# A change to a kernel

A Trainium2 kernel in raw Bass. Each change is traced through the code before it is run; then its result is given, and at the end why.

## The inputs

From the reference program:

~~~python
kernel_name = 'mk_xattn_seq_d2_seqx_r8_e36e69'
~~~

The reference program's inputs, by name, type and shape:

~~~text
x: float32 [64, 128, 128]
ctx_1024: float32 [64, 77, 128]
mask_Bx1xSxS2_fk0: float32 [64, 1, 128, 77]
L0_xattn_Wq: float32 [128, 128]
L0_xattn_bq: float32 [128]
L0_xattn_Wk: float32 [128, 128]
L0_xattn_bk: float32 [128]
L0_xattn_Wv: float32 [128, 128]
L0_xattn_bv: float32 [128]
L0_xattn_Wo: float32 [128, 128]
L0_xattn_bo: float32 [128]
L0_xattn_gamma: float32 [128]
L0_xattn_beta: float32 [128]
L1_xattn_attn_norm_w: float32 [128]
L1_xattn_to_qkv_w: float32 [128, 3072]
L1_xattn_to_out_w: float32 [1024, 128]
L1_xattn_persist_mem: float32 [16, 16, 64]
L1_xattn_mem_pool_norm_w: float32 [128]
L1_xattn_to_mem_tokens_w: float32 [128, 128]
L1_xattn_ff_norm_w: float32 [128]
L1_xattn_ff_w1: float32 [128, 682]
L1_xattn_ff_b1: float32 [682]
L1_xattn_ff_w2: float32 [341, 128]
L1_xattn_ff_b2: float32 [128]
~~~

## The kernel

This version passes the check below. Parts that the changes do not touch are left out, as marked.

~~~python
from contextlib import ExitStack
from functools import partial
import numpy as np
import concourse.bass as bass
from concourse import mybir
ALU = mybir.AluOpType
ACT = mybir.ActivationFunctionType
F32 = mybir.dt.float32
BF16 = mybir.dt.bfloat16
AX_X = mybir.AxisListType.X
B, S, D = 64, 128, 128
S2 = 77
H = 16
HD0 = D // H
DH = 64
INNER = H * DH
PAIRS = H // 2
SEG = 64
NSEG = S // SEG
NPM, NM = 16, 16
PRE = 1 + NPM
KEYS = SEG + PRE
VW = DH + 1
PVN = 96
DFF = 341
FCH = 3
FROWS = [128, 128, DFF - 256]
LN_EPS, RMS_EPS = 1e-5, 1.1920929e-07
CLAMP = 50.0
BANK = 512
NEG = -1e30
QK = ("q0", "k0", "q1", "k1")
def banks(ctx, nc, psum, stage, first_bank, n_banks, tasks):
    names = [t[0] for t in tasks]
    fills = [ctx.enter_context(nc.semaphore(f"{stage}_bank{first_bank + n}_filled")) for n in range(n_banks)]
    def at(task):
        return psum[:, first_bank + names.index(task) % n_banks, :]
    def fill(task):
        return fills[names.index(task) % n_banks]
    def is_filled(task, seq):
        n = names.index(task)
        uses = len(range(n % n_banks, len(names), n_banks))
        return fill(task), seq * uses + (n // n_banks + 1)
    def is_free(task, seq):
        n = names.index(task)
        if n >= n_banks:
            _, read, k, per_seq = tasks[n - n_banks]
            return read, seq * per_seq + k
        _, read, k, per_seq = tasks[max(range(n, len(names), n_banks))]
        return read, 0 if first(seq) else seq * per_seq + (k - per_seq)
    return at, fill, is_filled, is_free
def steps(semaphore, *names):
    return semaphore, lambda name, seq: seq * len(names) + (names.index(name) + 1)
def wait(eng, signal_count):
    signal, count = signal_count
    if not (isinstance(count, int) and count <= 0):
        eng.wait_ge(signal, count)
def passed(eng, signal):
    eng.sem_inc(signal, 1)
def first(seq):
    return isinstance(seq, int) and seq == 0
def build(nc, x, ctx_in, mask, Wq, bq, Wk, bk, Wv, bv, Wo, bo, gamma, beta, attn_norm_w, to_qkv_w,
          to_out_w, persist_mem, mem_pool_norm_w, to_mem_tokens_w, ff_norm_w, ff_w1, ff_b1, ff_w2, ff_b2,
          c_ident, c_rope, c_headmask, c_causal, c_shift, c_select, c_stack, out):
    with ExitStack() as ctx:
        def sb(name, shape, dt=F32):
            return ctx.enter_context(nc.sbuf_tensor(name, shape, dt))
        def sem(name):
            return ctx.enter_context(nc.semaphore(name))
        psum = ctx.enter_context(nc.psum_tensor("psum", [128, 8, BANK], F32))
        memv_dram = nc.dram_tensor("memv_dram", (B, INNER), F32, kind="Internal").ap()
# ... lines 72 to 75 left out
        w1 = sb("w1", [D, 2 * DFF])
        w2 = sb("w2", [128, FCH, D])
        cols = sb("cols", [128, 12])
        BQ, BK, NW, PW, FW = range(5)
        ff_bias = sb("ff_bias", [128, 2, FCH])
        half_bg = sb("half_bg", [128, FCH])
        bv_rep, bo_rep, ga_rep, be_rep, b2_rep = (sb(n, [128, D]) for n in ("bv_rep", "bo_rep", "ga_rep", "be_rep", "b2_rep"))
        ident = sb("ident", [128, 128])
# ... lines 84 to 99 left out
        VB = 4 * HD0 + 40
# ... lines 101 to 123 left out
        o = sb("o", [S, H, DH])
        oT = sb("oT", [128, PAIRS, S])
        x1 = sb("x1", [S, D])
        x1sq = sb("x1sq", [S, D])
        hn = sb("hn", [S, D])
        st1 = sb("st1", [S, 8])
        hnT = sb("hnT", [D, S])
        half_gate = sb("half_gate", [128, FCH, S])
        tanh_gate = sb("tanh_gate", [128, FCH, S])
        ug = sb("ug", [128, FCH, S])
        sT = sb("sT", [128, FCH, S])
        x1b = sb("x1b", [S, D])
        out_sb = sb("out_sb", [S, D])
# ... lines 137 to 173 left out
        xnT_ready = sem("xnT_ready")
        rope_ready = sem("rope_ready")
        rot_ready = sem("rot_ready")
        qk_ready = sem("qk_ready")
        memk_ready = sem("memk_ready")
        memv_in = sem("memv_in")
        v_ready = sem("v_ready")
        max_ready = sem("max_ready")
        mt_ready = sem("mt_ready")
        shift_ready = sem("shift_ready")
        probs_ready = sem("probs_ready")
        o_ready = sem("o_ready")
        oT_ready = sem("oT_ready")
        x1_ready = sem("x1_ready")
        hn_ready = sem("hn_ready")
        self_step = sem("self_step")
        hnT_ready = sem("hnT_ready")
        x1b_ready = sem("x1b_ready")
        gate_ready = sem("gate_ready")
        sT_ready = sem("sT_ready")
        silu_ready = sem("silu_ready")
        out_ready = sem("out_ready")
        out_stored = sem("out_stored")
        cross_at, cross_fill, cross_filled, cross_free = banks(ctx, nc, psum, "cross", 0, 2, [
            ("inT", inT_ready, 1, 1), ("qkv", qkv0_ready, 1, 1), *[(f"score{t}", z_ready, t + 1, 4) for t in range(4)],
            ("pv0", c0T_ready, 1, 2), ("pv1", c0T_ready, 2, 2), ("wo", r_ready, 1, 1)])
        self_at, self_fill, self_filled, self_free = banks(ctx, nc, psum, "self", 2, 4, [
            ("xnT", xnT_ready, 1, 1), ("q0", rope_ready, 1, 4), ("k0", rope_ready, 2, 4), ("v0", v_ready, 1, 2),
            ("q1", rope_ready, 3, 4), ("k1", rope_ready, 4, 4), ("v1", v_ready, 2, 2),
            *[(f"{name}T", qk_ready, t + 1, 4) for t, name in enumerate(QK)], *[(f"max{t}", max_ready, t + 1, 4) for t in range(4)],
            *[(f"score{t}", probs_ready, t + 1, 4) for t in range(3)], ("shift", shift_ready, 1, 1), ("score3", probs_ready, 4, 4),
            *[(f"pv{t}", o_ready, t + 1, 4) for t in range(4)], ("oT0", oT_ready, 1, 2)])
        ff_at, ff_fill, ff_filled, ff_free = banks(ctx, nc, psum, "ff", 6, 2, [
            ("oT1", oT_ready, 2, 2), ("out", x1_ready, 1, 1), ("hnT", hnT_ready, 1, 1), ("gate", gate_ready, 1, 1), ("lin", sT_ready, 1, 1), ("down", out_ready, 1, 1)])
        cross_steps = steps(cross_step, "rden0", "rden1", "bn", "mean", "y")
        self_steps = steps(self_step, "hi", *[f"rden{t}" for t in range(4)])
        weight_loads = [
            (wq[:], Wq), (wk[:], Wk), (wv[:], Wv), (wo[:], Wo), (wqkv[:], to_qkv_w),
            (wout[:], to_out_w.rearrange("(c p) n -> p c n", p=128)), (wmem[:], to_mem_tokens_w), (w1[:], ff_w1),
            (w2[:, 0:2, :], ff_w2[0:256, :].rearrange("(c p) n -> p c n", p=128)), (w2[0:FROWS[2], 2, :], ff_w2[256:DFF, :]),
            (ident[:], c_ident), (rope[:], c_rope), (headmask[:], c_headmask),
            (stage2[:, 0:SEG], c_causal), (stage2[:, SEG:2 * SEG], c_stack), (stage2[:, 2 * SEG:3 * SEG], c_shift),
            (stage[:], c_select), (pm_sb[:].rearrange("n (h d) -> n h d", h=H), persist_mem.rearrange("h n d -> n h d")),
        ]
        weight_loads += [(cols[:, n:n + 1], v.rearrange("(p a) -> p a", a=1))
                         for n, v in ((BQ, bq), (BK, bk), (NW, attn_norm_w), (PW, mem_pool_norm_w), (FW, ff_norm_w))]
        for part in range(2):
            for c in range(FCH):
                lo = part * DFF + 128 * c
                weight_loads.append((ff_bias[0:FROWS[c], part, c:c + 1],
                                     ff_b1[lo:lo + FROWS[c]].rearrange("(p a) -> p a", a=1)))
        weight_loads += [(t[:], v.rearrange("(a n) -> a n", a=1).broadcast_to([128, D]))
                         for t, v in ((bv_rep, bv), (bo_rep, bo), (ga_rep, gamma), (be_rep, beta), (b2_rep, ff_b2))]
        WEIGHTS_IN = 16 * len(weight_loads)
        def columns(name):
            lo = INNER * (name[0] == "k") + BANK * int(name[1])
            return slice(lo, lo + BANK)
        block = ctx.enter_context(nc.Block())
        def pipeline(eng, body):
            body(0, None, None)
            body(1, 0, None)
            body(2, 1, 0)
            with eng.Fori(1, B - 2) as i:
                body(i + 2, i + 1, i)
            body(None, B - 1, B - 2)
            body(None, None, B - 1)
        @block.sync
        def _(sp):
            sp.dma_start(ctx_all[:], ctx_in.rearrange("b s d -> s b d")).then_inc(ctx_all_in, 16)
            for dst, src in weight_loads:
                sp.dma_start(dst, src).then_inc(w_in, 16)
            sp.wait_ge(zeros_set, 2)
            for s in range(NSEG):
                sp.dma_start(vall[s][SEG + 1:KEYS, 0:H * VW].rearrange("n (h w) -> n h w", h=H)[:, :, 0:DH],
                             persist_mem.rearrange("h n d -> n h d")).then_inc(pm_v_in, 16)
            sp.wait_ge(setup_act, 7)
            sp.dma_start(memv_dram, memv[:]).then_inc(memv_stored, 16)
            sp.wait_ge(memv_stored, 16)
            def body(c, a, f):
                if c is not None:
                    if not first(c):
                        wait(sp, cross_filled("inT", c - 1))
                        passed(sp, sp_passed)
                    wait(sp, (xb_ready, c))
                    passed(sp, sp_passed)
                    sp.dma_start(x_sb[:], x[bass.ds(c, 1), :, :].rearrange("b s d -> (b s) d")).then_inc(x_in, 16)
                    sp.dma_start(ctx_sb[:], ctx_in[bass.ds(c, 1), :, :].rearrange("b s d -> (b s) d")).then_inc(ctx_loaded, 16)
                    sp.dma_start(mask_sb[:], mask[bass.ds(c, 1), :, :, :].rearrange("b u s k -> (b u s) k")).then_inc(mask_in, 16)
                if a is not None:
                    if not first(a):
                        wait(sp, self_filled("pv3", a - 1))
                        passed(sp, sp_passed)
                    for s in range(NSEG):
                        sp.dma_start(vall[s][SEG:SEG + 1, 0:H * VW].rearrange("n (h w) -> n h w", h=H)[:, :, 0:DH],
                                     memv_dram[bass.ds(a, 1), :].rearrange("b (h d) -> b h d", h=H)).then_inc(memv_in, 16)
                if f is not None:
                    sp.wait_ge(out_ready, f + 1)
                    passed(sp, sp_passed)
                    sp.dma_start(out[bass.ds(f, 1), :, :].rearrange("b s d -> (b s) d"), out_sb[:]).then_inc(out_stored, 16)
            pipeline(sp, body)
            sp.wait_ge(out_stored, 16 * B)
        @block.gpsimd
        def _(pool):
            for t in (*vall, qpad, kpad, v0, mt, half_gate, tanh_gate):
                nc.gpsimd.memset(t[:], 0.0).then_inc(zeros_step, 1)
            pool.wait_ge(zeros_step, 8)
            nc.gpsimd.memset(ones[:], 1.0)
            nc.gpsimd.memset(nhalf[:], -0.5)
            nc.gpsimd.memset(v0[:, :, :, 4 * HD0:5 * HD0], 1.0)
            for s in range(NSEG):
                nc.gpsimd.memset(vall[s][:, 0:H * VW].rearrange("n (h w) -> n h w", h=H)[:, :, DH:VW], 1.0).then_inc(zeros_step, 1)
            pool.wait_ge(zeros_step, 10)
            for s in range(NSEG):
                mem_col = vall[s][SEG:SEG + 1, 0:H * VW].rearrange("n (h w) -> n h w", h=H)[:, :, DH:VW]
                nc.gpsimd.memset(mem_col, float(NM)).then_inc(zeros_set, 1)
            pool.wait_ge(w_in, WEIGHTS_IN)
            pool.wait_ge(setup_dve, 3)
            nc.gpsimd.tensor_tensor(pool_st[:, 2:3], pool_st[:, 1:2], nhalf[0:B, :], ALU.pow).then_inc(setup_pool, 1)
            pool.wait_ge(setup_act, 7)
            def body(c, a, f):
                if f is not None:
                    pool.wait_ge(ms1_ready, f + 1)
                    nc.gpsimd.tensor_tensor(st1[:, 2:3], st1[:, 0:1], nhalf[:], ALU.pow).then_inc(rms1_ready, 1)
                    pool.wait_ge(x1_ready, f + 1)
                    wait(pool, (out_ready, f))
                    nc.gpsimd.tensor_tensor(x1b[:], x1[:], b2_rep[:], ALU.add).then_inc(x1b_ready, 1)
                if a is not None:
                    pool.wait_ge(xn_ready, a + 1)
                    wait(pool, (x1_ready, a))
                    passed(pool, pool_passed)
                    nc.gpsimd.tensor_scalar(y_keep[:], y[:], 1.0, 0.0, ALU.mult, ALU.add).then_inc(ykeep_ready, 1)
                if c is not None:
                    pool.wait_ge(x_in, (c + 1) * 16)
                    wait(pool, (xn_ready, c))
                    nc.gpsimd.tensor_tensor(xb[:], x_sb[:], bo_rep[:], ALU.add).then_inc(xb_ready, 1)
                if a is not None:
                    if not first(a):
                        wait(pool, self_filled("score3", a - 1))
                    mk = memk[:, bass.ds(a, 1), :].rearrange("p b c -> p c b").unsqueeze(2).broadcast_to([128, PAIRS, NSEG, 1])
                    nc.gpsimd.tensor_copy(kall[:, :, :, SEG:SEG + 1], mk).then_inc(memk_ready, 1)
                    for t, name in enumerate(QK):
                        pool.wait_ge(rope_ready, a * 4 + (t + 1))
                        sl = columns(name)
                        nc.gpsimd.tensor_tensor(ra[:, sl], ra[:, sl], rb[:, sl], ALU.add).then_inc(rot_ready, 1)
                if c is not None:
                    pool.wait_ge(var0_ready, c + 1)
                    nc.gpsimd.tensor_tensor(st0[:, 3:4], st0[:, 2:3], nhalf[:], ALU.pow).then_inc(rstd0_ready, 1)
                    pool.wait_ge(ms0_ready, c + 1)
                    nc.gpsimd.tensor_tensor(st0[:, 6:7], st0[:, 4:5], nhalf[:], ALU.pow).then_inc(rms0_ready, 1)
            pipeline(pool, body)
        @block.scalar
        def _(act):
            copy = lambda out, in_, **k: nc.scalar.activation(out, in_, ACT.Copy, **k)
            bank = lambda n: psum[:, n, :]
            act.wait_ge(w_in, WEIGHTS_IN)
            for n in range(FCH):
                nc.scalar.mul(half_bg[0:FROWS[n], n:n + 1], ff_bias[0:FROWS[n], 1, n:n + 1], 0.5)
            act.wait_ge(setup_pe, 1)
            copy(pool_T[:], bank(0)[:, 0:B], scale=1.0 / S2).then_inc(setup_act, 1)
            act.wait_ge(setup_pe, 3)
            copy(pool_nT[:], bank(2)[:, 0:B], scale=cols[:, PW:PW + 1]).then_inc(setup_act, 1)
            act.wait_ge(setup_pe, 4)
            copy(memT[:], bank(3)[:, 0:B]).then_inc(setup_act, 1)
            act.wait_ge(setup_pe, 5)
            copy(memk[:].rearrange("p b c -> p c b"), bank(4).rearrange("p (c b) -> p c b", c=PAIRS)).then_inc(setup_act, 1)
            for t in range(2):
                copy(memv[:, BANK * t:BANK * (t + 1)], bank(5 + t)[0:B, :], scale=float(NM)).then_inc(setup_act, 1)
            pk = bank(7)[:, 0:PAIRS * NPM].rearrange("p (c n) -> p c n", c=PAIRS)
            for s in range(NSEG):
                last = copy(kall[:, :, s, SEG + 1:KEYS], pk)
            last.then_inc(setup_act, 1)
            act.wait_ge(zeros_set, 2)
            def body(c, a, f):
                def values(t):
                    wait(act, self_filled(f"v{t}", a))
                    for s in range(NSEG):
                        dst = vall[s][0:SEG, VW * 8 * t:VW * 8 * (t + 1)].rearrange("n (h w) -> n h w", h=8)[:, :, 0:DH]
                        last = copy(dst, self_at(f"v{t}")[SEG * s:SEG * (s + 1), :].rearrange("n (h d) -> n h d", h=8))
                    last.then_inc(v_ready, 1)
                def turned(name):
                    wait(act, self_filled(f"{name}T", a))
                    p, pairs = self_at(f"{name}T"), slice(4 * int(name[1]), 4 * int(name[1]) + 4)
                    if name[0] == "k":
                        last = copy(kall[:, pairs, :, 0:SEG], p.rearrange("p (c s j) -> p c s j", c=4, s=NSEG))
                    else:
                        for h in range(2):
                            rows = slice(DH * h, DH * (h + 1))
                            last = copy(qpad[rows, pairs, :, h, :], p[rows, :].rearrange("p (c s i) -> p c s i", c=4, s=NSEG))
                    last.then_inc(qk_ready, 1)
                def exp_cross(t):
                    act.wait_ge(clip_ready, c * 4 + (t + 1))
                    zt = z0[:, 4 * t:4 * t + 4, :]
                    nc.scalar.activation(zt, zt, ACT.Exp, scale=float(HD0) ** -0.5).then_inc(exp0_ready, 1)
                if a is not None:
                    wait(act, self_filled("xnT", a))
                    copy(xnT[:], self_at("xnT")[:, 0:S], scale=cols[:, NW:NW + 1]).then_inc(xnT_ready, 1)
                if c is not None:
                    wait(act, cross_filled("inT", c))
                    wait(act, (z_ready, c * 4))
                    p = cross_at("inT")
                    copy(xT[:], p[:, 0:S])
                    copy(ctxT[:], p[:, S:S + S2])
                    copy(wT[:], p[0:S2, 256:256 + S], scale=0.5, bias=0.5).then_inc(inT_ready, 1)
                if f is not None:
                    wait(act, ff_filled("oT1", f))
                    copy(oT[:, 4:8, :].rearrange("p c s -> p (c s)"), ff_at("oT1")).then_inc(oT_ready, 1)
                if a is not None:
                    values(0)
                if f is not None:
                    wait(act, ff_filled("hnT", f))
                    copy(hnT[:], ff_at("hnT")[:, 0:S], scale=cols[:, FW:FW + 1]).then_inc(hnT_ready, 1)
                if a is not None:
                    values(1)
                if f is not None:
                    wait(act, ff_filled("gate", f))
                    for n in range(FCH):
                        m = FROWS[n]
                        for dst, function in ((tanh_gate, ACT.Tanh), (half_gate, ACT.Identity)):
                            last = nc.scalar.activation(dst[0:m, n, :], ff_at("gate")[0:m, S * n:S * (n + 1)], function,
                                                        scale=0.5, bias=half_bg[0:m, n:n + 1])
                    last.then_inc(gate_ready, 1)
                if c is not None:
                    exp_cross(0)
                    exp_cross(1)
                    exp_cross(2)
                if a is not None:
                    turned("q0")
                if c is not None:
                    exp_cross(3)
                if a is not None:
                    turned("k0")
                    turned("q1")
                    turned("k1")
                    for t in range(4):
                        wait(act, self_filled(f"score{t}", a))
                        nc.scalar.activation(probs[:, 2 * t:2 * t + 2, :, :, :].rearrange("k c s h i -> k (c s h i)"),
                                             self_at(f"score{t}")[0:KEYS, :], ACT.Exp, scale=float(DH) ** -0.5).then_inc(probs_ready, 1)
                    wait(act, self_filled("oT0", a))
                    copy(oT[:, 0:4, :].rearrange("p c s -> p (c s)"), self_at("oT0")).then_inc(oT_ready, 1)
            pipeline(act, body)
        @block.vector
        def _(dve):
            V = nc.vector
            def then(ins, steps_of, name, seq):
                semaphore, done = steps_of
                ins.then_inc(semaphore, 1)
                wait(dve, (semaphore, done(name, seq)))
            dve.wait_ge(w_in, WEIGHTS_IN)
            V.tensor_copy(ident_b[:], ident[:])
            V.tensor_copy(causal_b[:], stage2[:, 0:SEG])
            V.tensor_copy(stack_b[:], stage2[:, SEG:2 * SEG])
            V.tensor_copy(shift_b[:], stage2[:, 2 * SEG:3 * SEG])
            V.tensor_copy(select_b[:].rearrange("p n k -> p (n k)"), stage[:]).then_inc(consts_cast, 1)
            dve.wait_ge(setup_pe, 2)
            V.tensor_copy(pool_n[:, 0, :], psum[0:B, 1, 0:D]).then_inc(setup_dve, 1)
            dve.wait_ge(setup_dve, 1)
            V.tensor_tensor_reduce(out=pool_n[:, 1, :], in0=pool_n[:, 0, :], in1=pool_n[:, 0, :], scale=1.0, scalar=0.0,
                                   op0=ALU.mult, op1=ALU.add, accum_out=pool_st[:, 0:1]).then_inc(setup_dve, 1)
            dve.wait_ge(setup_dve, 2)
            V.tensor_scalar(pool_st[:, 1:2], pool_st[:, 0:1], 1.0 / D, RMS_EPS, ALU.mult, ALU.add).then_inc(setup_dve, 1)
            dve.wait_ge(setup_pool, 1)
            V.tensor_scalar(pool_n[:, 2, :], pool_n[:, 0, :], pool_st[:, 2:3], None, ALU.mult).then_inc(setup_dve, 1)
            dve.wait_ge(zeros_set, 2)
            def body(c, a, f):
                def rotary(name):
                    wait(dve, self_filled(name, a))
                    sl = columns(name)
                    p = self_at(name).rearrange("n (h d) -> n h d", h=8)
                    V.tensor_tensor(ra[:, sl].rearrange("n (h d) -> n h d", h=8), p,
                                    rope[:, 0, :].unsqueeze(1).broadcast_to([S, 8, DH]), ALU.mult)
                    p = self_at(name).rearrange("n (h e t) -> n h e t", h=8, t=2)[:, :, :, ::-1]
                    V.tensor_tensor(rb[:, sl].rearrange("n (h e t) -> n h e t", h=8, t=2), p,
                                    rope[:, 1, :].rearrange("n (e t) -> n e t", t=2).unsqueeze(1).broadcast_to([S, 8, DH // 2, 2]),
                                    ALU.mult).then_inc(rope_ready, 1)
                def masked(t):
                    wait(dve, cross_filled(f"score{t}", c))
                    V.tensor_tensor(z0[:, 4 * t:4 * t + 4, :], cross_at(f"score{t}")[0:S2, :].rearrange("k (h q) -> k h q", h=4),
                                    wT[:].unsqueeze(1).broadcast_to([S2, 4, S]), ALU.mult).then_inc(z_ready, 1)
                def clamped(t):
                    lim = CLAMP * float(HD0) ** 0.5
                    zt = z0[:, 4 * t:4 * t + 4, :]
                    dve.wait_ge(z_ready, c * 4 + (t + 1))
                    passed(dve, dve_passed)
                    V.tensor_scalar(zt, zt, lim, -lim, ALU.min, ALU.max).then_inc(clip_ready, 1)
                def context_sums(t):
                    wait(dve, cross_filled(f"pv{t}", c))
                    V.reciprocal(rden0[:, t, :], cross_at(f"pv{t}")[:, 0:S]).then_inc(cross_step, 1)
                def context(t):
                    wait(dve, (cross_step, cross_steps[1](f"rden{t}", c)))
                    for half in (0, 64):
                        row = 64 * t + half // 2
                        last = V.tensor_tensor(c0T[row:row + 32, :], cross_at(f"pv{t}")[half:half + 32, 0:S],
                                               rden0[half + 32:half + 64, t, :], ALU.mult)
                    last.then_inc(c0T_ready, 1)
                def normalised(t):
                    wait(dve, self_filled(f"pv{t}", a))
                    p = self_at(f"pv{t}")[:, 0:4 * PVN].rearrange("n (h w) -> n h w", h=4)
                    then(V.reciprocal(rden1[:, 4 * t:4 * t + 4].unsqueeze(2), p[:, :, DH:VW]), self_steps, f"rden{t}", a)
                    V.tensor_tensor(o[:, 4 * t:4 * t + 4, :], p[:, :, 0:DH],
                                    rden1[:, 4 * t:4 * t + 4].unsqueeze(2).broadcast_to([S, 4, DH]), ALU.mult).then_inc(o_ready, 1)
                if f is not None:
                    wait(dve, ff_filled("out", f))
                    dve.wait_ge(ykeep_ready, f + 1)
                    wait(dve, (x1b_ready, f))
                    V.tensor_tensor(x1[:], ff_at("out")[:, 0:D], y_keep[:], ALU.add).then_inc(x1_ready, 1)
                    dve.wait_ge(x1_ready, f + 1)
                    V.tensor_tensor_reduce(out=x1sq[:], in0=x1[:], in1=x1[:], scale=1.0 / D, scalar=RMS_EPS, op0=ALU.mult, op1=ALU.add,
                                           accum_out=st1[:, 0:1]).then_inc(ms1_ready, 1)
                if a is not None:
                    rotary("q0")
                if f is not None:
                    if not first(f):
                        wait(dve, ff_filled("hnT", f - 1))
                    dve.wait_ge(rms1_ready, f + 1)
                    V.tensor_scalar(hn[:], x1[:], st1[:, 2:3], None, ALU.mult).then_inc(hn_ready, 1)
                if a is not None:
                    rotary("k0")
                if c is not None:
                    wait(dve, cross_filled("qkv", c))
                    p = cross_at("qkv")
                    V.tensor_scalar(q0T[:], p[:, 0:S], cols[:, BQ:BQ + 1], None, ALU.add)
                    V.scalar_tensor_tensor(out=kpad[:], in0=p[:, S:S + S2].unsqueeze(1).broadcast_to([D, H, S2]),
                                           scalar=cols[:, BK:BK + 1], in1=headmask[:].unsqueeze(2).broadcast_to([D, H, S2]),
                                           op0=ALU.add, op1=ALU.mult)
                    V.tensor_tensor(v0[:, :, :, 0:HD0], p[0:S2, 256:384].rearrange("k (g r d) -> k g r d", g=4, r=4),
                                    bv_rep[0:S2, :].rearrange("k (g r d) -> k g r d", g=4, r=4), ALU.add).then_inc(qkv0_ready, 1)
                if a is not None:
                    rotary("q1")
                    rotary("k1")
                if c is not None:
                    dve.wait_ge(inT_ready, c + 1)
                    masked(0)
                    masked(1)
                    clamped(0)
                if c is not None:
                    clamped(1)
                    masked(2)
                    clamped(2)
                    masked(3)
                    clamped(3)
                if f is not None:
                    dve.wait_ge(gate_ready, f + 1)
                    V.scalar_tensor_tensor(out=ug[:], in0=tanh_gate[:], scalar=1.0, in1=half_gate[:],
                                           op0=ALU.add, op1=ALU.mult).then_inc(silu_ready, 1)
                    wait(dve, ff_filled("lin", f))
                    dve.wait_ge(silu_ready, f + 1)
                    for n in range(FCH):
                        m = FROWS[n]
                        last = V.scalar_tensor_tensor(out=sT[0:m, n, :], in0=ff_at("lin")[0:m, S * n:S * (n + 1)],
                                                      scalar=ff_bias[0:m, 0, n:n + 1], in1=ug[0:m, n, :], op0=ALU.add, op1=ALU.mult)
                    last.then_inc(sT_ready, 1)
                if c is not None:
                    context_sums(0)
                    context_sums(1)
                if a is not None:
                    for t in range(4):
                        wait(dve, self_filled(f"max{t}", a))
                        V.reduce_max(mx[:, 4 * t:4 * t + 4], self_at(f"max{t}")[:, 0:4 * KEYS].rearrange("n (h k) -> n h k", h=4),
                                     AX_X).then_inc(max_ready, 1)
                    dve.wait_ge(max_ready, a * 4 + 4)
                    for s in range(NSEG):
# ... lines 535 to 545 left out
                if a is not None:
                    wait(dve, self_filled("shift", a))
                    V.tensor_copy(shift_b[0:64, :], self_at("shift")[0:64, 0:SEG]).then_inc(shift_ready, 1)
                if c is not None:
                    wait(dve, cross_filled("wo", c))
# ... lines 551 to 559 left out
                if f is not None:
                    wait(dve, ff_filled("down", f))
                    dve.wait_ge(x1b_ready, f + 1)
                    wait(dve, (out_stored, f * 16))
                    V.tensor_tensor(out_sb[:], ff_at("down")[:, 0:D], x1b[:], ALU.add).then_inc(out_ready, 1)
                if c is not None:
                    wait(dve, (ykeep_ready, c))
# ... lines 567 to 583 left out
            pipeline(dve, body)
        @block.tensor
        def _(pe):
            mm = partial(nc.tensor.matmul, start=True, stop=True, skip_group_check=True)
            bank = lambda n: psum[:, n, :]
            pe.wait_ge(ctx_all_in, 16)
            pe.wait_ge(zeros_set, 2)
            for b in range(B):
                last = mm(bank(0)[:, b:b + 1], ctx_all[:, b, :], ones[:])
            last.then_inc(setup_pe, 1)
            pe.wait_ge(w_in, WEIGHTS_IN)
            pe.wait_ge(setup_act, 1)
            nc.tensor.transpose(bank(1)[0:B, 0:D], pool_T[:], ident[:]).then_inc(setup_pe, 1)
            pe.wait_ge(setup_dve, 4)
            nc.tensor.transpose(bank(2)[:, 0:B], pool_n[:, 2, :], ident[0:B, 0:B]).then_inc(setup_pe, 1)
            pe.wait_ge(setup_act, 2)
            mm(bank(3)[:, 0:B], wmem[:], pool_nT[:]).then_inc(setup_pe, 1)
            pe.wait_ge(setup_act, 3)
            for n in range(PAIRS):
                mm(bank(4)[:, B * n:B * (n + 1)], wqkv[:, INNER + 128 * n:INNER + 128 * (n + 1)], memT[:])
            for t in range(2):
                mm(bank(5 + t)[0:B, :], memT[:], wqkv[:, 2 * INNER + BANK * t:2 * INNER + BANK * (t + 1)])
            for n in range(PAIRS):
                last = nc.tensor.transpose(bank(7)[:, NPM * n:NPM * (n + 1)], pm_sb[:, 128 * n:128 * (n + 1)], ident[0:NPM, 0:NPM])
            last.then_inc(setup_pe, 1)
            pe.wait_ge(setup_act, 7)
# ... lines 610 to 614 left out
            def body(c, a, f):
                def project(name):
                    lo = INNER * "qkv".index(name[0]) + BANK * int(name[1])
                    wait(pe, self_free(name, a))
                    mm(self_at(name), xnT[:], wqkv[:, lo:lo + BANK]).then_inc(self_fill(name), 1)
                def scores(t):
                    wait(pe, self_free(f"score{t}", a))
                    for n in range(4):
                        pair, s = 2 * t + n // 2, n % 2
                        mm(self_at(f"score{t}")[0:KEYS, 128 * n:128 * (n + 1)], kall[:, pair, s, :],
                           qpad[:, pair, s, :, :].rearrange("p h i -> p (h i)"), start=n == 0, stop=False)
                def less_maxima(t):
                    for n in range(4):
                        pair, s = 2 * t + n // 2, n % 2
                        p = self_at(f"score{t}")[0:KEYS, 128 * n:128 * (n + 1)]
                        for h in range(2):
                            last = mm(p[:, SEG * h:SEG * (h + 1)], select_b[:, (2 * pair + h) * NSEG + s, :], shift_b[:], start=False)
                    last.then_inc(self_fill(f"score{t}"), 1)
                def weigh(t):
                    for n in range(4):
                        pair, h = 2 * t + n // 2, n % 2
                        for s in range(NSEG):
                            w = VW * (4 * t + n)
                            last = mm(self_at(f"pv{t}")[SEG * s:SEG * (s + 1), PVN * n:PVN * (n + 1)],
                                      probs[:, pair, s, h, :], vall[s][:, w:w + PVN])
                    last.then_inc(self_fill(f"pv{t}"), 1)
                def turn_heads(t, bank, filled):
                    for n in range(4):
                        pair = 4 * t + n
                        last = nc.tensor.transpose(bank[:, 128 * n:128 * (n + 1)],
                                                   o[:, 2 * pair:2 * pair + 2, :].rearrange("n h d -> n (h d)"), ident[:])
                    last.then_inc(filled, 1)
                if a is not None:
                    wait(pe, self_free("xnT", a))
                    pe.wait_ge(xn_ready, a + 1)
                    nc.tensor.transpose(self_at("xnT")[:, 0:S], xn[:], ident[:]).then_inc(self_fill("xnT"), 1)
                if c is not None:
                    wait(pe, cross_free("inT", c))
                    pe.wait_ge(x_in, (c + 1) * 16)
                    pe.wait_ge(ctx_loaded, (c + 1) * 16)
                    pe.wait_ge(mask_in, (c + 1) * 16)
                    p = cross_at("inT")
                    nc.tensor.transpose(p[:, 0:S], x_sb[:], ident[:])
                    nc.tensor.transpose(p[:, S:S + S2], ctx_sb[:], ident[0:S2, 0:S2])
                    nc.tensor.transpose(p[0:S2, 256:256 + S], mask_sb[:], ident[:]).then_inc(cross_fill("inT"), 1)
                if f is not None:
                    wait(pe, ff_free("oT1", f))
                    pe.wait_ge(o_ready, f * 4 + 4)
                    turn_heads(1, ff_at("oT1"), ff_fill("oT1"))
                    wait(pe, ff_free("out", f))
                    for n in range(PAIRS):
                        if n % 4 == 0:
                            pe.wait_ge(oT_ready, f * 2 + (n // 4 + 1))
                        last = mm(ff_at("out")[:, 0:D], oT[:, n, :], wout[:, n, :], start=n == 0, stop=n == PAIRS - 1)
                    last.then_inc(ff_fill("out"), 1)
                if a is not None:
                    pe.wait_ge(xnT_ready, a + 1)
                    project("q0")
                    project("k0")
                if c is not None:
                    wait(pe, cross_free("qkv", c))
                    pe.wait_ge(inT_ready, c + 1)
                    p = cross_at("qkv")
                    mm(p[:, 0:S], wq[:], xT[:])
                    mm(p[:, S:S + S2], wk[:], ctxT[:])
                    mm(p[0:S2, 256:256 + D], ctxT[:], wv[:]).then_inc(cross_fill("qkv"), 1)
                if a is not None:
                    project("v0")
                    project("q1")
                    project("k1")
                if f is not None:
                    wait(pe, ff_free("hnT", f))
                    pe.wait_ge(hn_ready, f + 1)
                    nc.tensor.transpose(ff_at("hnT")[:, 0:S], hn[:], ident[:]).then_inc(ff_fill("hnT"), 1)
                if a is not None:
                    project("v1")
                if f is not None:
                    pe.wait_ge(hnT_ready, f + 1)
                    for name, part in (("gate", 1), ("lin", 0)):
                        wait(pe, ff_free(name, f))
                        for n in range(FCH):
                            lo = DFF * part + 128 * n
                            last = mm(ff_at(name)[0:FROWS[n], S * n:S * (n + 1)], w1[:, lo:lo + FROWS[n]], hnT[:])
                        last.then_inc(ff_fill(name), 1)
                if c is not None:
                    pe.wait_ge(qkv0_ready, c + 1)
                    for t in range(4):
                        wait(pe, cross_free(f"score{t}", c))
                        for n in range(4):
                            last = mm(cross_at(f"score{t}")[0:S2, S * n:S * (n + 1)], kpad[:, 4 * t + n, :], q0T[:])
                        last.then_inc(cross_fill(f"score{t}"), 1)
                if a is not None:
                    for t, name in enumerate(QK):
                        wait(pe, self_free(f"{name}T", a))
                        pe.wait_ge(rot_ready, a * 4 + (t + 1))
                        lo = columns(name).start
                        for n in range(4):
                            last = nc.tensor.transpose(self_at(f"{name}T")[:, 128 * n:128 * (n + 1)],
                                                       ra[:, lo + 128 * n:lo + 128 * (n + 1)], ident[:])
                        last.then_inc(self_fill(f"{name}T"), 1)
                if c is not None:
                    for t in range(2):
                        wait(pe, cross_free(f"pv{t}", c))
                        pe.wait_ge(exp0_ready, c * 4 + (2 * t + 2))
                        for r in range(4):
                            for g in (2 * t, 2 * t + 1):
                                half, lo = 64 * (g % 2), 4 * VB * g + 64 * r
                                last = mm(cross_at(f"pv{t}")[half:half + 64, 0:S], v0_flat[:, lo:lo + 64],
                                          z0[:, 4 * g + r, :], start=r == 0, stop=r == 3)
                        last.then_inc(cross_fill(f"pv{t}"), 1)
                if a is not None:
                    pe.wait_ge(qk_ready, a * 4 + 4)
                    pe.wait_ge(memk_ready, a + 1)
                    for t in range(4):
                        p = self_at(f"max{t}")[:, 0:4 * KEYS].rearrange("n (h k) -> n h k", h=4)
                        mm(p[:, :, 0:SEG], ident_b[:], causal_b[:].unsqueeze(1).broadcast_to([128, 4, SEG]), stop=False)
                        for n in range(4):
                            pair, h = 2 * t + n // 2, n % 2
                            for s in range(NSEG):
                                last = mm(p[SEG * s:SEG * (s + 1), n, :], q_hi[:, pair, s, h, :], k_hi[:, pair, s, :], start=False)
                        last.then_inc(self_fill(f"max{t}"), 1)
                if f is not None:
                    wait(pe, ff_free("down", f))
                    pe.wait_ge(sT_ready, f + 1)
                    for n in range(FCH):
                        m = FROWS[n]
                        last = mm(ff_at("down")[:, 0:D], sT[0:m, n, :], w2[0:m, n, :], start=n == 0, stop=n == FCH - 1)
                    last.then_inc(ff_fill("down"), 1)
                if a is not None:
                    for t in range(3):
                        scores(t)
                if a is not None:
                    pe.wait_ge(mt_ready, a + 1)
                    mm(self_at("shift")[0:64, 0:SEG], mt[:].rearrange("n s t h -> n (s t h)"), stack_b[:]).then_inc(self_fill("shift"), 1)
                if c is not None:
                    pe.wait_ge(c0T_ready, c * 2 + 2)
                    mm(cross_at("wo")[:, 0:D], c0T[:], wo[:]).then_inc(cross_fill("wo"), 1)
                if a is not None:
                    pe.wait_ge(shift_ready, a + 1)
                    for t in range(3):
                        less_maxima(t)
                    scores(3)
                    less_maxima(3)
                    pe.wait_ge(v_ready, a * 2 + 2)
                    pe.wait_ge(memv_in, a * 32 + 32)
                    pe.wait_ge(probs_ready, a * 4 + 2)
                    weigh(0)
                    pe.wait_ge(probs_ready, a * 4 + 3)
                    weigh(1)
                    weigh(2)
                    pe.wait_ge(probs_ready, a * 4 + 4)
                    weigh(3)
                    pe.wait_ge(o_ready, a * 4 + 2)
                    turn_heads(0, self_at("oT0"), self_fill("oT0"))
            pipeline(pe, body)
    return nc
def constants():
    f = np.float32
    inv = (f(1.0) / f(10000.0) ** (np.arange(0, DH, 2, dtype=f) / f(DH))).astype(f)
    ang = (np.arange(S, dtype=f)[:, None] * inv[None, :]).astype(f).astype(np.float64)
    cos, sin = np.cos(ang), np.sin(ang)
    rope = np.stack([np.repeat(cos, 2, 1), np.stack([-sin, sin], -1).reshape(S, DH)], 1).astype(f)
    headmask = (np.arange(D)[:, None] // HD0 == np.arange(H)[None, :]).astype(f)
    i = np.arange(SEG)
    causal = np.tile(np.where(i[None, :] > i[:, None], NEG, 0.0), (NSEG, 1)).astype(f)
    stack = np.tile(np.eye(SEG), (NSEG, 1)).astype(f)
    shift = np.concatenate([np.zeros((64, SEG)), np.where(i[:, None] > i[None, :], NEG, 0.0)]).astype(f)
    select = np.zeros((128, H, NSEG, KEYS), f)
    for s in range(NSEG):
        for part in range(2):
            for h in range(H):
                select[s * 32 + part * 16 + h, h, s, :] = 1.0
    for j in range(SEG):
        select[64 + j, :, :, j] = 1.0
    return {"c_ident": np.eye(128, dtype=f), "c_rope": rope, "c_headmask": headmask, "c_causal": causal,
            "c_shift": shift, "c_select": select.reshape(128, -1), "c_stack": stack}
INPUTS = ["x", "ctx_1024", "mask_Bx1xSxS2_fk0"] + [f"L0_xattn_{n}" for n in ("Wq", "bq", "Wk", "bk", "Wv", "bv", "Wo", "bo", "gamma", "beta")] + [
    f"L1_xattn_{n}" for n in ("attn_norm_w", "to_qkv_w", "to_out_w", "persist_mem", "mem_pool_norm_w", "to_mem_tokens_w",
                              "ff_norm_w", "ff_w1", "ff_b1", "ff_w2", "ff_b2")]
def kernel(**inputs):
    import concourse.bacc as bacc
    from concourse.bass_utils import run_bass_kernel_spmd
    nc = bacc.Bacc("TRN2", target_bir_lowering=False, num_devices=1)
    arrays, args = {}, []
    for name, value in [(n, inputs[n]) for n in INPUTS] + list(constants().items()):
        value = np.ascontiguousarray(value)
        arrays[f"in_{name}"] = value
        args.append(nc.dram_tensor(f"in_{name}", value.shape, mybir.dt.from_np(value.dtype), kind="ExternalInput").ap())
    out = nc.dram_tensor("out", (B, S, D), F32, kind="ExternalOutput").ap()
    build(nc, *args, out)
    return run_bass_kernel_spmd(nc, [arrays], core_ids=[0]).results[0]["out"]
~~~

## The check

Each version is built for the chip and then run in the instruction-level simulator with its race detector on. The run must end, and the outputs must be finite and agree with the reference within bounds. A version can fail by a data race, a semaphore race, a deadlock, NaN or inf, wrong values, a read of memory that it has not written, or a refusal by the build. The simulator fills memory that was never written with NaN and refuses most reads of bytes that still belong to an earlier tile. The race detector takes semaphore waits and drains, with what follows from them, as order. Queue order serves between TensorE's matmuls and transposes, except in the row-tile case below; on another engine it does not order a compute instruction's write after an earlier compute instruction's read, whatever the distance. It also counts as data races, when nothing orders them, two engines on one PSUM bank and 32-partition quadrant, reads included; two matmuls from different row tiles of one tiling mode into one bank and quadrant; and two Pool instructions in which different Q7 cores both read or both write the same 16 partitions, the cores being counted from each operand's start partition. A wait on an engine's compute instruction covers its earlier compute instructions. Most reads of SBUF or PSUM bytes last written under another tensor's name are refused, padding included.

## Change 1, to the kernel above

~~~diff
--- before.py
+++ after.py
@@ -199,12 +199,13 @@
             ("pv0", c0T_ready, 1, 2), ("pv1", c0T_ready, 2, 2), ("wo", r_ready, 1, 1)])
         self_at, self_fill, self_filled, self_free = banks(ctx, nc, psum, "self", 2, 4, [
             ("xnT", xnT_ready, 1, 1), ("q0", rope_ready, 1, 4), ("k0", rope_ready, 2, 4), ("v0", v_ready, 1, 2),
-            ("q1", rope_ready, 3, 4), ("k1", rope_ready, 4, 4), ("v1", v_ready, 2, 2),
+            ("q1", rope_ready, 3, 4), ("k1", rope_ready, 4, 4),
             *[(f"{name}T", qk_ready, t + 1, 4) for t, name in enumerate(QK)], *[(f"max{t}", max_ready, t + 1, 4) for t in range(4)],
+            ("v1", v_ready, 2, 2),
             *[(f"score{t}", probs_ready, t + 1, 4) for t in range(3)], ("shift", shift_ready, 1, 1), ("score3", probs_ready, 4, 4),
-            *[(f"pv{t}", o_ready, t + 1, 4) for t in range(4)], ("oT0", oT_ready, 1, 2)])
+            *[(f"pv{t}", o_ready, t + 1, 4) for t in range(4)]])
         ff_at, ff_fill, ff_filled, ff_free = banks(ctx, nc, psum, "ff", 6, 2, [
-            ("oT1", oT_ready, 2, 2), ("out", x1_ready, 1, 1), ("hnT", hnT_ready, 1, 1), ("gate", gate_ready, 1, 1), ("lin", sT_ready, 1, 1), ("down", out_ready, 1, 1)])
+            *[(f"oT{t}", oT_ready, t + 1, 2) for t in range(2)], ("out", x1_ready, 1, 1), ("hnT", hnT_ready, 1, 1), ("gate", gate_ready, 1, 1), ("lin", sT_ready, 1, 1), ("down", out_ready, 1, 1)])
         cross_steps = steps(cross_step, "rden0", "rden1", "bn", "mean", "y")
         self_steps = steps(self_step, "hi", *[f"rden{t}" for t in range(4)])
         weight_loads = [
@@ -360,6 +361,9 @@
                             rows = slice(DH * h, DH * (h + 1))
                             last = copy(qpad[rows, pairs, :, h, :], p[rows, :].rearrange("p (c s i) -> p c s i", c=4, s=NSEG))
                     last.then_inc(qk_ready, 1)
+                def heads(t):
+                    wait(act, ff_filled(f"oT{t}", f))
+                    copy(oT[:, 4 * t:4 * t + 4, :].rearrange("p c s -> p (c s)"), ff_at(f"oT{t}")).then_inc(oT_ready, 1)
                 def exp_cross(t):
                     act.wait_ge(clip_ready, c * 4 + (t + 1))
                     zt = z0[:, 4 * t:4 * t + 4, :]
@@ -367,6 +371,8 @@
                 if a is not None:
                     wait(act, self_filled("xnT", a))
                     copy(xnT[:], self_at("xnT")[:, 0:S], scale=cols[:, NW:NW + 1]).then_inc(xnT_ready, 1)
+                if f is not None:
+                    heads(0)
                 if c is not None:
                     wait(act, cross_filled("inT", c))
                     wait(act, (z_ready, c * 4))
@@ -375,15 +381,12 @@
                     copy(ctxT[:], p[:, S:S + S2])
                     copy(wT[:], p[0:S2, 256:256 + S], scale=0.5, bias=0.5).then_inc(inT_ready, 1)
                 if f is not None:
-                    wait(act, ff_filled("oT1", f))
-                    copy(oT[:, 4:8, :].rearrange("p c s -> p (c s)"), ff_at("oT1")).then_inc(oT_ready, 1)
+                    heads(1)
                 if a is not None:
                     values(0)
                 if f is not None:
                     wait(act, ff_filled("hnT", f))
                     copy(hnT[:], ff_at("hnT")[:, 0:S], scale=cols[:, FW:FW + 1]).then_inc(hnT_ready, 1)
-                if a is not None:
-                    values(1)
                 if f is not None:
                     wait(act, ff_filled("gate", f))
                     for n in range(FCH):
@@ -404,12 +407,11 @@
                     turned("k0")
                     turned("q1")
                     turned("k1")
+                    values(1)
                     for t in range(4):
                         wait(act, self_filled(f"score{t}", a))
                         nc.scalar.activation(probs[:, 2 * t:2 * t + 2, :, :, :].rearrange("k c s h i -> k (c s h i)"),
                                              self_at(f"score{t}")[0:KEYS, :], ACT.Exp, scale=float(DH) ** -0.5).then_inc(probs_ready, 1)
-                    wait(act, self_filled("oT0", a))
-                    copy(oT[:, 0:4, :].rearrange("p c s -> p (c s)"), self_at("oT0")).then_inc(oT_ready, 1)
             pipeline(act, body)
         @block.vector
         def _(dve):
@@ -505,11 +507,10 @@
                     masked(0)
                     masked(1)
                     clamped(0)
-                if c is not None:
+                    masked(2)
                     clamped(1)
-                    masked(2)
+                    masked(3)
                     clamped(2)
-                    masked(3)
                     clamped(3)
                 if f is not None:
                     dve.wait_ge(gate_ready, f + 1)
@@ -638,12 +639,14 @@
                             last = mm(self_at(f"pv{t}")[SEG * s:SEG * (s + 1), PVN * n:PVN * (n + 1)],
                                       probs[:, pair, s, h, :], vall[s][:, w:w + PVN])
                     last.then_inc(self_fill(f"pv{t}"), 1)
-                def turn_heads(t, bank, filled):
+                def turn_heads(t):
+                    wait(pe, ff_free(f"oT{t}", f))
+                    pe.wait_ge(o_ready, f * 4 + (2 * t + 2))
                     for n in range(4):
                         pair = 4 * t + n
-                        last = nc.tensor.transpose(bank[:, 128 * n:128 * (n + 1)],
+                        last = nc.tensor.transpose(ff_at(f"oT{t}")[:, 128 * n:128 * (n + 1)],
                                                    o[:, 2 * pair:2 * pair + 2, :].rearrange("n h d -> n (h d)"), ident[:])
-                    last.then_inc(filled, 1)
+                    last.then_inc(ff_fill(f"oT{t}"), 1)
                 if a is not None:
                     wait(pe, self_free("xnT", a))
                     pe.wait_ge(xn_ready, a + 1)
@@ -658,9 +661,8 @@
                     nc.tensor.transpose(p[:, S:S + S2], ctx_sb[:], ident[0:S2, 0:S2])
                     nc.tensor.transpose(p[0:S2, 256:256 + S], mask_sb[:], ident[:]).then_inc(cross_fill("inT"), 1)
                 if f is not None:
-                    wait(pe, ff_free("oT1", f))
-                    pe.wait_ge(o_ready, f * 4 + 4)
-                    turn_heads(1, ff_at("oT1"), ff_fill("oT1"))
+                    turn_heads(0)
+                    turn_heads(1)
                     wait(pe, ff_free("out", f))
                     for n in range(PAIRS):
                         if n % 4 == 0:
@@ -681,13 +683,12 @@
                 if a is not None:
                     project("v0")
                     project("q1")
-                    project("k1")
                 if f is not None:
                     wait(pe, ff_free("hnT", f))
                     pe.wait_ge(hn_ready, f + 1)
                     nc.tensor.transpose(ff_at("hnT")[:, 0:S], hn[:], ident[:]).then_inc(ff_fill("hnT"), 1)
                 if a is not None:
-                    project("v1")
+                    project("k1")
                 if f is not None:
                     pe.wait_ge(hnT_ready, f + 1)
                     for name, part in (("gate", 1), ("lin", 0)):
@@ -722,6 +723,13 @@
                                 last = mm(cross_at(f"pv{t}")[half:half + 64, 0:S], v0_flat[:, lo:lo + 64],
                                           z0[:, 4 * g + r, :], start=r == 0, stop=r == 3)
                         last.then_inc(cross_fill(f"pv{t}"), 1)
+                if f is not None:
+                    wait(pe, ff_free("down", f))
+                    pe.wait_ge(sT_ready, f + 1)
+                    for n in range(FCH):
+                        m = FROWS[n]
+                        last = mm(ff_at("down")[:, 0:D], sT[0:m, n, :], w2[0:m, n, :], start=n == 0, stop=n == FCH - 1)
+                    last.then_inc(ff_fill("down"), 1)
                 if a is not None:
                     pe.wait_ge(qk_ready, a * 4 + 4)
                     pe.wait_ge(memk_ready, a + 1)
@@ -733,14 +741,7 @@
                             for s in range(NSEG):
                                 last = mm(p[SEG * s:SEG * (s + 1), n, :], q_hi[:, pair, s, h, :], k_hi[:, pair, s, :], start=False)
                         last.then_inc(self_fill(f"max{t}"), 1)
-                if f is not None:
-                    wait(pe, ff_free("down", f))
-                    pe.wait_ge(sT_ready, f + 1)
-                    for n in range(FCH):
-                        m = FROWS[n]
-                        last = mm(ff_at("down")[:, 0:D], sT[0:m, n, :], w2[0:m, n, :], start=n == 0, stop=n == FCH - 1)
-                    last.then_inc(ff_fill("down"), 1)
-                if a is not None:
+                    project("v1")
                     for t in range(3):
                         scores(t)
                 if a is not None:
@@ -764,8 +765,6 @@
                     weigh(2)
                     pe.wait_ge(probs_ready, a * 4 + 4)
                     weigh(3)
-                    pe.wait_ge(o_ready, a * 4 + 2)
-                    turn_heads(0, self_at("oT0"), self_fill("oT0"))
             pipeline(pe, body)
     return nc
 def constants():
~~~

### Trace

1. The diff, hunk by hunk.
- Self list: `v1` moves behind `max3`, `oT0` leaves; 24 tasks on PSUM banks 2–5.
- Ff list: `oT0` joins in front; 7 tasks on banks 6–7.
- ACT: `heads(t)` added; `heads(0)` follows the `xnT` copy, `heads(1)` replaces the old `oT1` copy.
- ACT: `values(1)` moves from after the `hnT` copy to after `turned("k1")`; the tail copy of `oT0` is gone.
- DVE: `masked`/`clamped` are interleaved differently (`z0`, `z_ready`, `clip_ready`).
- PE: `turn_heads` takes its own waits; both calls sit in stage f; the tail call goes.
- PE: `project("k1")` takes the place of `project("v1")`; `v1` is projected after the max loop; `down` moves before the max loop.

2. Self numbering by hand: xnT 0, q0 1, k0 2, v0 3, q1 4, k1 5, q0T 6, k0T 7, q1T 8, k1T 9, max0–max3 10–13, v1 14, score0–2 15–17, shift 18, score3 19, pv0–pv3 20–23. Modulo 4, slot 0 holds xnT, q1, q1T, max2, score1, pv0. Slot 1 holds q0, k1, k1T, max3, score2, pv1. Slot 2 holds k0, q0T, max0, v1, shift, pv2. Slot 3 holds v0, k0T, max1, score0, score3, pv3. The issue order on PE is the same as the list order. Each slot has 6 uses per sequence, so `is_filled` counts seq*6 + n//4 + 1, consistent with the increments.

3. Does every self task wait for the previous reader of its slot? `project`, the `xnT` transpose, the turned transposes and `scores` call `self_free`. With a=0: q1 waits xnT_ready 1, k1 waits rope_ready 1, q0T's slot needs rope_ready 2, k0T needs v_ready 1, q1T rope_ready 3, k1T rope_ready 4. v1 waits max_ready 1, score0 waits max_ready 2, score1 waits 3, score2 waits 4, score3 waits probs_ready 1. For a=1, xnT waits pv0's read, o_ready 1; a middle a=30 waits o_ready 117; a=63 waits 249. These are covered. The tasks that do not call `self_free` are max, shift and pv, which need their own check.

4. Max tasks: the PE line before them is `pe.wait_ge(qk_ready, a * 4 + 4)`, which covers qk_ready 1–4 for slots 2, 3, 0, 1. Closed. The pv tasks: pv0 needs probs_ready 2 and `weigh(0)` comes after `pe.wait_ge(probs_ready, a * 4 + 2)`; pv1 needs 3, waited; pv2 succeeds shift, whose reader signals shift_ready, waited earlier as `a + 1`; pv3 needs probs_ready 4, waited.

5. Shift: its slot is 18 % 4 = 2, bank 4. The previous user is now n=14, `v1`, read by ACT with signal v_ready count 2 of 2. The PE lines are `pe.wait_ge(mt_ready, a + 1)` then `mm(self_at("shift")[0:64, 0:SEG], ...)`. In the earlier version n=14 was max3, whose reader is DVE `reduce_max`; `dve.wait_ge(max_ready, a * 4 + 4)` stands ahead of the block that follows it, so the mt chain followed that read. Does anything now put ACT's read of v1 before the shift matmul?

6. Between `project("v1")` and the shift matmul, PE's waits are `self_free` for score0–2, i.e. max_ready a*4+2, +3, +4, all DVE, and mt_ready. The first v_ready wait for count a*2+2 is `pe.wait_ge(v_ready, a * 2 + 2)`, after `less_maxima(3)`, thus after the shift. ACT's `values(1)` waits `self_filled("v1", a)`, then copies `self_at("v1")[0:64, :]` and `[64:128, :]`. After it, the next ACT work is exp of score0, which waits for `less_maxima(0)`, itself after the shift. So no ACT signal later than `values(1)` can reach PE in time.

7. Could mt_ready carry it? The DVE lines 535–545 are left out and unchanged; nothing printed in DVE or Pool waits on v_ready. The chain to mt_ready as printed starts at max0–max3, filled by PE before v1. Trip a=0: max3 filled, v1 filled, score0–2 issued as DVE finishes maxima, mt_ready 1, shift issued; ACT may still be in `turned("k1")` or in the copy. Trips a=30 and a=63 are the same.

8. The consequence: PE writes bank 4, partitions 0–63, columns 0–63, while ACT reads bank 4, partitions 0–63 of all 512 columns, with no order between them. The same bytes are involved (head 0 of v1, segment 0), and also the same bank and quadrants. The Trainium skill's PSUM page states that a TensorE write and a ScalarE read on one bank and quadrant collide, and that a semaphore has to guard them. The passing ACT copy is two instructions; the first reads partitions 0–63, exactly the pair that meets the shift.

9. Ff list: oT0 0, oT1 1, out 2, hnT 3, gate 4, lin 5, down 6. Slot 0: oT0, out, gate, down; slot 1: oT1, hnT, lin. `out` waits oT_ready f*2+1, hnT f*2+2, gate x1_ready, lin hnT_ready, down gate_ready; oT0 waits out_ready of the previous sequence, oT1 sT_ready of it. All call `ff_free`. Closed.

10. Deadlock by `heads(0)` ahead of the `inT` copy? PE issues the xnT and inT transposes before `turn_heads(0)`, neither needing ACT's pending inT copy. `turn_heads(1)` needs o_ready f*4+4 from the previous trip. No cycle. `values(1)` on ACT needs max_ready 1, whose DVE predecessor `context_sums` needs exp0_ready 4, issued earlier on ACT. `down` on PE needs sT_ready, whose DVE work precedes `context_sums` and depends on gate and lin, both earlier on PE. No cycle.

11. DVE interleave: `masked(2)` needs score2, which waits z_ready c*4+1 from `masked(0)`; `masked(3)` needs z_ready c*4+2. `clamped(t)` waits z_ready c*4+t+1, already issued. Closed. `o` and `oT`: the next writes follow later PE fills, past the transposes and the `out` matmuls in PE order. `vall` in `values(1)`: its fill follows the previous `weigh` on PE. Closed.

12. Weighing: one fault stands, the shift matmul overwriting v1's bank with no wait on v_ready. It appears in the first sequence. Wrong values would be a possible result of it, but the race detector judges order and should report first. The forecast is a data race on PSUM bank 4 between ACT's v1 copy and PE's shift matmul.

Verdict before the run: it fails with a data race (chance of passing: 4 in 100).

### Result

The version failed with a data race.

~~~text
PsumBankConflict: PSUM bank conflict (core 0): PE WRITE(psum) and the earlier Activation READ(psum) both use PSUM bank 4, partitions 0-31, and nothing orders them: the earlier instruction is Activation instruction #35 and engine PE is only synchronized with Activation instructions through #34.
Prior Instruction I-398 : ACT Activation wait:S[self_bank4_filled]>=4 out=[dt.float32@vall0_set+520:[[1071, 64], [65, 8], [1, 64]]] in=[dt.float32@psum_set+2048:[[4096, 64], [1, 512]], 0, 1, 0] func=ActivationFunctionType.Copy 
Current Instruction I-1477 :  PE Matmult wait:S[mt_ready]>=1 out=[dt.float32@psum_set+2048:[[4096, 64], [1, 64]]] in=[dt.bfloat16@stack_b_set:[[64, 128], [1, 64]], dt.bfloat16@mt_set:[[64, 128], [1, 64]]] start_tensor_calc=True stop_tensor_calc=True tile_size=(128, 64) tile_position=(0, 0)  update:S[self_bank4_filled]++1
~~~

## Trying a fix

Steps 5 to 8 found it: I-398 is ACT instruction #35, the first `v1` copy on bank 4, and the shift matmul I-1477 waits only for mt_ready. A repair can make PE wait for v_ready 2; `self_free("shift", a)` names exactly that previous reader.

~~~diff
--- before.py
+++ after.py
@@ -746,4 +746,5 @@
                         scores(t)
                 if a is not None:
+                    wait(pe, self_free("shift", a))
                     pe.wait_ge(mt_ready, a + 1)
                     mm(self_at("shift")[0:64, 0:SEG], mt[:].rearrange("n s t h -> n (s t h)"), stack_b[:]).then_inc(self_fill("shift"), 1)
~~~

The new wait resolves to v_ready a*2+2, raised by the last `v1` copy, so both ACT reads precede the shift matmul. A deadlock is the new risk: `values(1)` needs only the `v1` fill and earlier ACT work, all enabled by PE before this wait, while the score exponentials come later. The other unguarded tasks, max and pv, are covered by qk_ready, probs_ready and shift_ready. What remains is a fault hidden by the first message or in left-out lines. Chance of passing: 93 in 100.

The patched version passed the check.

The run confirms that the added wait orders the `v1` reads before the shift matmul and that no further fault shows in the simulator; it was not run on a chip. The patch cures the fault. Its count is raised by the second copy, on partitions 64–127, which the shift does not touch, so the harmless overlap of that second copy with the shift is given up as well. The later `v_ready` wait for a*2+2 is now redundant.

## Why change 1 failed

A bank's refill must wait for its previous reader; the code's `is_free` gives that rule. Before the change slot 2's reader ahead of `shift` was DVE, on `max3`, and `dve.wait_ge(max_ready, a * 4 + 4)` stood ahead of the left-out block, so `mt_ready` likely carried the order. A chip is open to harm too: PE may overwrite unread `v1` values, or the two accesses may collide in the bank.

The trace in hindsight. The forecast was right. Steps 5, 6 and 8 decided it and hold: the previous user of the slot, the missing wait before the shift, and the bank shared by PE and ACT. A false detail stands in step 7: "ACT may still be in `turned("k1")`". PE's `pe.wait_ge(qk_ready, a * 4 + 4)` ahead of the max loop means that `turned("k1")` has finished; of the two, only `values(1)` can be outstanding. Step 7 also rested on left-out DVE lines for the `mt_ready` chain; the message settles that they give no order with that ACT copy. Step 11's account of `o` rests partly on left-out calls of `normalised`. The trace named no second fault, and the patched version passed with this wait alone added, which agrees with its findings on deadlock and the ff banks.

To carry over. When a task moves within a rotating PSUM bank list, recompute each slot's predecessor and check every fill that skips the free wait: the order it borrowed may have come from a reader on a different engine.
